# A change to a kernel

A Trainium2 kernel in raw Bass for eight cores. Each change is traced through the code before it is run; then its result is given, and at the end why.

## The inputs

From the reference program:

~~~python
kernel_name = 'mk_recurrent_d1_jaxref_1024_b81198'
def setup_inputs(seed: int = 0):
    np.random.seed(seed)
    _w = jnp.asarray
    def _L0_attn_setup():
        import jax, jax.numpy as jnp
        import numpy as np
        DIM = 1024
        NUM_HEADS = 16
        NUM_KV_HEADS = 2
        HEAD_DIM = DIM // NUM_HEADS
        REPEATS = NUM_HEADS // NUM_KV_HEADS
        WINDOW = 256
        HALF = WINDOW // 2
        BATCH, SEQ = (2, 2048)
        key = jax.random.key(seed)
        ks = jax.random.split(key, 9)
        sc = 1.0 / np.sqrt(DIM)
        return {'x': jax.random.normal(ks[0], (BATCH, SEQ, DIM), jnp.float32), 'Wq': jax.random.normal(ks[1], (DIM, NUM_HEADS * HEAD_DIM), jnp.float32) * sc, 'bq': jax.random.normal(ks[2], (NUM_HEADS * HEAD_DIM,), jnp.float32) * 0.01, 'Wk': jax.random.normal(ks[3], (DIM, NUM_KV_HEADS * HEAD_DIM), jnp.float32) * sc, 'bk': jax.random.normal(ks[4], (NUM_KV_HEADS * HEAD_DIM,), jnp.float32) * 0.01, 'Wv': jax.random.normal(ks[5], (DIM, NUM_KV_HEADS * HEAD_DIM), jnp.float32) * sc, 'bv': jax.random.normal(ks[6], (NUM_KV_HEADS * HEAD_DIM,), jnp.float32) * 0.01, 'Wo': jax.random.normal(ks[7], (DIM, DIM), jnp.float32) * sc, 'bo': jax.random.normal(ks[8], (DIM,), jnp.float32) * 0.01}
    _L0_attn_in = _L0_attn_setup()
    def _L0_ffn_setup():
        import jax, jax.numpy as jnp
        import numpy as np
        B, S, H, E = (2, 8192, 1024, 8)
        SCALE = 0.5
        key = jax.random.key(seed)
        k1, k2 = jax.random.split(key)
        x = jax.random.normal(k1, (B, S, H), dtype=jnp.float32)
        gate_w = jax.random.normal(k2, (E, H), dtype=jnp.float32) * 0.02
        coeff = SCALE * (1.0 + 0.05 * jnp.arange(E, dtype=jnp.float32))
        expert_w = coeff[:, None, None] * jnp.eye(H, dtype=jnp.float32)
        return {'x': x, 'gate_w': gate_w, 'expert_w': expert_w}
    _L0_ffn_in = _L0_ffn_setup()
    _d = {
        "L0_attn_x": _L0_attn_in["x"],
        "L0_attn_Wq": _L0_attn_in["Wq"],
        "L0_attn_bq": _L0_attn_in["bq"],
        "L0_attn_Wk": _L0_attn_in["Wk"],
        "L0_attn_bk": _L0_attn_in["bk"],
        "L0_attn_Wv": _L0_attn_in["Wv"],
        "L0_attn_bv": _L0_attn_in["bv"],
        "L0_attn_Wo": _L0_attn_in["Wo"],
        "L0_attn_bo": _L0_attn_in["bo"],
        "L0_ffn_gate_w": _L0_ffn_in["gate_w"],
        "L0_ffn_expert_w": _L0_ffn_in["expert_w"],
    }
    _x0 = _d["L0_attn_x"]
    _d["L0_attn_x"] = jax.random.normal(jax.random.fold_in(jax.random.key(seed), 1), (2, 8192, 1024), dtype=_x0.dtype)
    del _x0
    return _d
~~~

## The kernel

This version passes the check below. Parts that the changes do not touch are left out, as marked.

~~~python
import numpy as np
import ml_dtypes
from contextlib import ExitStack
import concourse.bass as bass
import concourse.mybir as mybir
from concourse.bass_utils import run_bass_kernel_spmd
from concourse.bass_core_rust import IndirectOffsetOnAxis
F32 = mybir.dt.float32
BF16 = mybir.dt.bfloat16
I32 = mybir.dt.int32
U8 = mybir.dt.uint8
AX = mybir.AxisListType.X
ALU = mybir.AluOpType
AF = mybir.ActivationFunctionType
D = 1024
HB = 8
TC = 2048
TH = 2304
NCH = 18
NT = 16
NE = 8
NEG = -1.0e30
VW = 65
NS = 23
NXR = 5
W_BASE = 8320
def build_program():
    nc = bass.Bass("TRN2", target_bir_lowering=False, dynamic_dma_scratch_size=8192)
    ap = lambda *a, **k: nc.dram_tensor(*a, kind="ExternalInput", **k).ap()
    x_halo = ap("x_halo", [TH, D], F32)
    wq = ap("wq", [D, D], F32)
    wk = ap("wk", [D, 128], F32)
    wv = ap("wv", [D, 136], F32)
    wo = ap("wo", [D, D], F32)
    expert_t = ap("expert_t", [NE, D, D], F32)
    bvr = ap("bvr", [1, 136], F32)
    bor = ap("bor", [128, D], F32)
    edge_r = ap("edge_r", [1, 256], F32)
    consts_bf = ap("consts_bf", [128, 576], BF16)
    consts_f = ap("consts_f", [128, 100], F32)
    xn_d = nc.dram_tensor("xn_d", [TC, D], BF16, kind="Internal").ap()
    g_d = nc.dram_tensor("g_d", [TC + NS * 128, D], BF16, kind="Internal").ap()
    y = nc.dram_tensor("y", [TC, D], F32, kind="ExternalOutput").ap()
    es = ExitStack()
    sb = lambda n, s, dt=F32: es.enter_context(nc.sbuf_tensor(n, s, dt))
    psa = lambda n, s, dt=F32: es.enter_context(nc.psum_tensor(n, s, dt))
    sem = lambda n: es.enter_context(nc.semaphore(n))
    with es:
        W = sb("W", [128, NE * HB * D], BF16)
# ... lines 50 to 53 left out
        x_first = [W[:, 49152 + i * 2048:51200 + i * 2048].bitcast(F32) for i in range(4)]
        x_t = [W[:, t * 2048:(t + 1) * 2048].bitcast(F32) for t in range(NT)]
        g_t = [W[:, 32768 + t * 1024:32768 + (t + 1) * 1024] for t in range(NT)]
        y_t = [W[:, 49152 + i * 2048:49152 + (i + 1) * 2048].bitcast(F32) for i in range(4)]
        X = sb("X", [128, 4096], BF16)
        x_two = [X[:, i * 2048:(i + 1) * 2048].bitcast(F32) for i in range(2)]
        x_ch = [x_first[ch] if ch < 4 else x_two[ch % 2] for ch in range(NCH)]
        bo_b = X[:, 2048:4096].bitcast(F32)
        OT = sb("OT", [128, (2 * NT + 2) * 512], BF16)
        O = [OT[:, (w + 2) * 512:(w + 3) * 512] for w in range(2 * NT)]
        w_k = OT[:, 34 * 512 - 2112:34 * 512 - 1088]
        w_v = OT[:, 34 * 512 - 1088:34 * 512]
        PP = sb("PP", [128, 9216], BF16)
        P = [PP[:, b * 2304:(b + 1) * 2304] for b in range(2)]
        PT = [PP[:, 4608 + b * 2304:4608 + (b + 1) * 2304] for b in range(2)]
        w_o = PP[:, 0:8192]
        KV = sb("KV", [128, TH + NCH * 2 * VW], BF16)
        KT = KV[:, 0:TH]
        V = KV[:, TH:TH + NCH * 2 * VW]
        sg = [KV[:, b * 2048:(b + 1) * 2048].bitcast(F32) for b in range(2)]
        QX = sb("QX", [128, 6144], BF16)
        QT = [QX[:, b * 1024:(b + 1) * 1024] for b in range(2)]
        xnT = [QX[:, 2048 + b * 1024:3072 + b * 1024] for b in range(2)]
        xnbf = [QX[:, 4096 + b * 1024:5120 + b * 1024] for b in range(2)]
        xT = [QX[:, b * 1024:(b + 1) * 1024] for b in range(2)]
        xr = [QX[:, 2048 + b * 1024:3072 + b * 1024] for b in range(3)] + [X[:, b * 1024:(b + 1) * 1024] for b in range(2)]
        Pm = QX[:, 2048:4096]
        wgt = QX[:, 4096:4352].bitcast(F32)
        oh = QX[:, 4352:4480]
        cmp_a = QX[:, 4480:4736]
        cmp_e = QX[:, 4736:4904]
        rs_f = QX[:, 4904:5224].bitcast(F32)
        nch, pre_a, pre_b = rs_f[:, 0:8], rs_f[:, 8:16], rs_f[:, 16:24]
        rank, base, wrap, chk, slot = [rs_f[:, 24 + i * 16:40 + i * 16] for i in range(5)]
        top, top2 = rs_f[:, 104:120], rs_f[:, 120:136]
        ex_f = rs_f[:, 136:160]
        Cm = QX[:, 5224:5992]
        gat_i, sca_i, ex_i = [QX[:, 5992 + i * 48:6040 + i * 48].bitcast(I32) for i in range(3)]
        ids = wgt[:, 0:24]
        padv = wgt[:, 24:48]
        idf = wgt[:, 48:72]
        VO = sb("VO", [128, 1560], BF16)
        VP = [VO[:, b * 780:(b + 1) * 780] for b in range(2)]
        gst = [VO[:, 0:1024], PP[:, 8192:9216]]
        c_bf = sb("c_bf", [128, 576], BF16)
        id_bf, m_e, low, iot = [c_bf[:, i * 128:(i + 1) * 128] for i in range(4)]
        m_m = c_bf[:, 512:576]
        ones = sb("ones", [128, 128], BF16)
# ... lines 102 to 106 left out
        G = sb("G", [128, NT * NE], F32)
# ... lines 108 to 116 left out
        psP = psa("psP", [128, 1024], F32)
        psT = psP[:, :].bitcast(BF16)
        psV = psB[:, 0:512]
        psO = psB[:, 512:1024]
# ... lines 121 to 136 left out
        s_kv = sem("s_kv")
        s_kev = sem("s_kev")
        s_q = sem("s_q")
        s_qt = sem("s_qt")
        s_tr = sem("s_tr")
        s_tb = [sem("s_tb0"), sem("s_tb1")]
        s_vp = sem("s_vp")
        s_S = sem("s_S")
        s_mx = sem("s_mx")
        s_exp = sem("s_exp")
        s_pv = sem("s_pv")
        s_rden = sem("s_rden")
        s_oev = sem("s_oev")
        s_ot = [sem("s_ot0"), sem("s_ot1")]
        s_oh = sem("s_oh")
        s_rank = sem("s_rank")
        s_pc = sem("s_pc")
        s_tab = sem("s_tab")
        s_gidx = sem("s_gidx")
        s_xr = [sem(f"s_xr{i}") for i in range(NXR)]
        s_z = sem("s_z")
        s_zx = sem("s_zx")
        s_g = sem("s_g")
        s_gw = [sem("s_gw0"), sem("s_gw1")]
        s_bo = sem("s_bo")
        s_xt = [sem(f"s_xt{t}") for t in range(NT)]
        s_gt = [sem(f"s_gt{t}") for t in range(NT)]
        s_wo = sem("s_wo")
        s_cb = sem("s_cb")
        s_cm = sem("s_cm")
        s_sum = sem("s_sum")
        s_y = [sem(f"s_y{i}") for i in range(4)]
        NW = 2 * NT
        STEPS = [(T, s) for T in range(-4, 17) for s in range(8)]
        piece = {}
        for T, s in STEPS:
            u, i = 2 * T + s // 4, s % 4
            if s == 0 and 0 <= T + 3 < NCH:
                piece["x", T + 3] = len(piece)
            if i >= 1 and 0 <= u - 1 < NW:
                piece["p", u - 1, i - 1] = len(piece)
        for c in range(NS):
            piece["f", c] = len(piece)
        def wq_half(h, r):
            return w_q[:, r * 4 * D:(r + 1) * 4 * D].rearrange("p (b d) -> p b d", b=4)[:, :, h * 512:(h + 1) * 512]
        def bank(n):
            return (n % 2) * 1024
        def copied(n):
            return s_tb[n % 2], n // 2 + 1
        def stores_of(ch):
            return 16 * ((ch - 1) // 2 + 1)
        def edge_of(ch):
            return 0 if ch == 0 else 2 if ch == NCH - 1 else 1
        def sync_program(E):
            def load_x(ch):
                if ch >= 3:
                    E.wait_ge(s_xn, ch - 2)
                if ch >= 6:
                    E.wait_ge(s_xn, ch - 1)
                E.dma_start(out=x_ch[ch], in_=x_halo[ch * 128:(ch + 1) * 128, :]).then_inc(s_x[ch % 4], 16)
            def store_xn(ch):
                E.wait_ge(s_xn, ch + 1)
                E.dma_start(out=xn_d[(ch - 1) * 128:ch * 128, :], in_=xnbf[ch % 2]).then_inc(s_xw[ch % 2], 16)
            def transpose_heads(w):
                E.wait_ge(s_oev, 2 * w + 2)
                if w >= 2:
                    E.wait_ge(s_ot[w % 2], 16 * (w // 2))
                E.dma_start_transpose(out=OT[:, w * 512:(w + 1) * 512].rearrange("p (c q) -> p c q", c=4),
                                      in_=O[w]).then_inc(s_ot[w % 2], 16)
            for ch in range(4):
                load_x(ch)
            for T in range(-4, 17):
                if 1 <= T + 4 <= 16:
                    store_xn(T + 4)
                if 4 <= T + 7 < NCH and T < -1:
                    load_x(T + 7)
                if 6 <= T + 6 < NCH:
                    load_x(T + 6)
                for w in (2 * T - 2, 2 * T - 1):
                    if 0 <= w < NW:
                        transpose_heads(w)
            def load_xt(t):
                E.dma_start(out=x_t[t], in_=x_halo[128 + t * 128:256 + t * 128, :]).then_inc(s_xt[t], 16)
            def load_gt(t):
                E.dma_start(out=g_t[t], in_=g_d[t * 128:(t + 1) * 128, :]).then_inc(s_gt[t], 16)
            E.wait_ge(s_xn, NCH)
            E.dma_start(out=bo_b, in_=bor).then_inc(s_bo, 16)
            for t in range(NT):
                if t % 4 == 0:
                    E.wait_ge(s_z, 16 + t // 4)
                load_xt(t)
            E.wait_ge(s_gw[0], 16 * ((NS + 1) // 2))
            E.wait_ge(s_gw[1], 16 * (NS // 2))
            for t in range(NT):
                load_gt(t)
        def gpsimd_program(E):
            E.dma_start(out=w_k.rearrange("p (b d) -> p b d", b=HB),
                        in_=wk.rearrange("(b p) d -> p b d", p=128)).then_inc(s_cg, 16)
            E.dma_start(out=w_v.rearrange("p (b d) -> p b d", b=HB),
                        in_=wv.rearrange("(b p) d -> p b d", p=128)).then_inc(s_cg, 16)
            E.dma_start(out=bv_row[:], in_=bvr).then_inc(s_cg, 16)
            E.dma_start(out=edge2[:], in_=edge_r).then_inc(s_cg, 16)
            def ln_apply(ch):
                E.wait_ge(s_rs, ch + 1)
                E.wait_ge(s_tr, piece["x", ch - 2] + 1)
                E.wait_ge(s_xw[ch % 2], stores_of(ch - 2))
                E.tensor_scalar(out=xnbf[ch % 2], in0=x_ch[ch], scalar1=stats2[:, (ch % 2) * 2:(ch % 2) * 2 + 1],
                                scalar2=rstd[:, ch % 2:ch % 2 + 1], op0=ALU.subtract, op1=ALU.mult).then_inc(s_xn, 1)
            def masked_v(t):
                vp = VP[t % 2].rearrange("p (i g k e) -> p i g k e", i=3, g=2, k=2)
                v = V.rearrange("p (c g e) -> p c g e", g=2, e=VW)
# ... lines 248 to 258 left out
            def load_expert(e):
                E.dma_start(out=w_e[e].rearrange("p (b d) -> p b d", b=HB),
                            in_=expert_t[e].rearrange("(b p) d -> p b d", p=128)).then_inc(s_we, 16)
            for T in range(-1, 16):
# ... lines 263 to 268 left out
                if T == 15:
                    E.wait_ge(s_q, 4 * NT)
                    load_expert(7)
            def gather(c):
                if c == 0:
                    E.wait_ge(s_gidx, 1)
                    E.wait_ge(s_xw[0], 128)
                    E.wait_ge(s_xw[1], 128)
                if c >= NXR:
                    E.wait_ge(s_zx, c - NXR + 1)
                E.indirect_dma_start(out=xr[c % NXR], out_offset=None, in_=xn_d,
                                     in_offset=IndirectOffsetOnAxis(gat_i[:, c:c + 1], 0)).then_inc(s_xr[c % NXR], 16)
            def scatter(c):
                E.wait_ge(s_g, c + 1)
                E.indirect_dma_start(out=g_d, out_offset=IndirectOffsetOnAxis(sca_i[:, c:c + 1], 0),
                                     in_=gst[c % 2], in_offset=None).then_inc(s_gw[c % 2], 16)
            def load_wo(kb):
                if kb == 0:
                    E.wait_ge(s_pv, 2 * NW)
                E.dma_start(out=w_o[:, kb * D:(kb + 1) * D], in_=wo[kb * 128:(kb + 1) * 128, :]).then_inc(s_wo_in, 16)
            for c in range(NXR):
                gather(c)
            for c in range(NS):
                if c + NXR < NS:
                    gather(c + NXR)
                scatter(c)
                if 2 <= c < 2 + HB:
                    load_wo(c - 2)
            for t in range(NT):
                E.wait_ge(s_cm, t + 1)
                E.wait_ge(s_xt[t], 16)
                E.tensor_tensor(out=y_t[t % 4], in0=y_t[t % 4], in1=x_t[t], op=ALU.add).then_inc(s_sum, 1)
        def tensor_program(E):
            def ln_transposes(ch):
                n = piece["x", ch]
                E.wait_ge(s_xn, ch + 1)
                if ch == 0:
                    E.wait_ge(s_ca, 32)
                if n >= 2:
                    E.wait_ge(*copied(n - 2))
                for hb in range(HB):
                    ins = E.transpose(psT[:, bank(n) + hb * 128:bank(n) + (hb + 1) * 128],
                                      xnbf[ch % 2][:, hb * 128:(hb + 1) * 128], id_bf)
                ins.then_inc(s_tr, 1)
            def kv_proj(ch):
                xs = xnT[ch % 2]
                inside = (edge2[0:1, 0:128], ones[0:1, :], edge2[0:1, 128:256])[edge_of(ch)]
                E.wait_ge(*copied(piece["x", ch]))
                if ch == 0:
                    E.wait_ge(s_cg, 64)
                if ch >= 3:
                    E.wait_ge(s_qt, 2 * (ch - 2))
                elif ch >= 1:
                    E.wait_ge(s_kev, ch)
                for hb in range(HB):
                    E.matmul(psO[:, 0:128], w_k[:, hb * 128:(hb + 1) * 128], xs[:, hb * 128:(hb + 1) * 128],
                             start=(hb == 0), stop=(hb == HB - 1))
                for hb in range(HB):
                    E.matmul(psO[:, 128:264], xs[:, hb * 128:(hb + 1) * 128], w_v[:, hb * 136:(hb + 1) * 136],
                             start=(hb == 0), stop=False)
                ins = E.matmul(psO[:, 128:264], inside, bv_row[:], start=False, stop=True)
                ins.then_inc(s_kv, 1)
            def q_proj(t, r):
                xs = xnT[(t + 1) % 2]
# ... lines 333 to 338 left out
                for j in (2 * r, 2 * r + 1):
                    out = psO[:, (j % 4) * 128:(j % 4 + 1) * 128]
                    for kb in range(HB):
                        ins = E.matmul(out, w_q[:, kb * D + j * 128:kb * D + (j + 1) * 128],
                                       xs[:, kb * 128:(kb + 1) * 128], start=(kb == 0), stop=(kb == HB - 1))
                ins.then_inc(s_q, 1)
            def scores(w, i):
                k = 4 * w + i
# ... lines 347 to 357 left out
                for g in range(2):
                    edges = psA[:, at + g * 512:at + g * 512 + 288].rearrange("p (c e) -> p c e", e=32)[:, 0:9:8, :]
                    ins = E.matmul(edges, m_e[64 * g:64 * g + 64, :],
                                   m_m[64 * g:64 * g + 64, :].rearrange("p (c e) -> p c e", e=32),
                                   start=False, stop=True, skip_group_check=True)
                ins.then_inc(s_S, 1)
            def probs_transposes(w, third):
                n = piece["p", w, third]
                if third == 0:
                    E.wait_ge(s_exp, 4 * w + 4)
                E.wait_ge(*copied(n - 2))
                for c in range(6):
                    src = (third * 6 + c) * 128
                    ins = E.transpose(psT[:, bank(n) + c * 128:bank(n) + (c + 1) * 128], P[w % 2][:, src:src + 128], id_bf)
                ins.then_inc(s_tr, 1)
            def weighted(w, g):
                t, b = w // 2, w % 2
                if g == 0:
                    E.wait_ge(*copied(piece["p", w, 0]))
                    E.wait_ge(*copied(piece["p", w, 1]))
                    E.wait_ge(s_vp, t + 1)
                else:
                    E.wait_ge(*copied(piece["p", w, 2]))
                if w + g >= 1:
                    E.wait_ge(s_oev, 2 * w + g)
                for c, i, m in ((0, 0, 0), (1, 0, 1), (2, 0, None), (3, 1, 1), (4, 1, None),
                                (5, 2, 1), (6, 2, None), (7, 3, 1), (8, 3, 2)):
                    pt = PT[b][:, g * 1152 + c * 128:g * 1152 + (c + 1) * 128]
                    if m is None:
                        ins = E.matmul(psV[:, i * VW:(i + 2) * VW], pt,
                                       VP[t % 2][:, (i * 2 + g) * 2 * VW:(i * 2 + g + 1) * 2 * VW],
                                       start=False, stop=False, skip_group_check=True)
                    else:
                        o = (t + m) * 2 * VW + g * VW
                        ins = E.matmul(psV[:, i * VW:(i + 1) * VW], pt, V[:, o:o + VW],
                                       start=(c == 0), stop=(c == 8), skip_group_check=True)
                ins.then_inc(s_pv, 1)
            def ranks():
                E.wait_ge(s_oh, 1)
                E.wait_ge(s_qt, 2 * NT)
                E.wait_ge(s_one, 1)
                E.matmul(psO[:, 0:128], low, oh, start=True, stop=False, skip_group_check=True)
                for j in range(1, NT):
                    E.matmul(psO[:, j * NE:128], ones[:], oh[:, 0:128 - j * NE], start=False, stop=False,
                             skip_group_check=True)
                for t in range(NT):
                    ins = E.matmul(psO[:, 128:136], ones[:], oh[:, t * NE:(t + 1) * NE], start=False,
                                   stop=(t == NT - 1), skip_group_check=True)
                ins.then_inc(s_rank, 1)
            def table():
                E.wait_ge(s_pc, 1)
                for t in range(NT):
                    ins = E.matmul(psO[:, 0:48], Pm[:, t * 128:(t + 1) * 128], Cm[:, t * 48:(t + 1) * 48],
                                   start=(t == 0), stop=(t == NT - 1))
                ins.then_inc(s_tab, 1)
            def ffn_transposes(c):
                n = piece["f", c]
                E.wait_ge(s_xr[c % NXR], 16 * (c // NXR + 1))
                E.wait_ge(*copied(n - 2))
                for hb in range(HB):
                    ins = E.transpose(psT[:, bank(n) + hb * 128:bank(n) + (hb + 1) * 128],
                                      xr[c % NXR][:, hb * 128:(hb + 1) * 128], id_bf)
                ins.then_inc(s_tr, 1)
            def load_choice(c):
                reg = E.alloc_register(f"chosen{c}")
                E.reg_load(reg, ex_i[0:1, c:c + 1])
                return reg, E.snap(reg, donate=True, min_val=0, max_val=NE - 1)
            def ffn_matmuls(c, expert):
                z = psA[:, (c % 2) * 1024:(c % 2) * 1024 + 1024]
                E.wait_ge(*copied(piece["f", c]))
                if c == 0:
                    E.wait_ge(s_we, 16 * NE)
                    E.wait_ge(s_exp, 4 * NW)
                if c >= 2:
                    E.wait_ge(s_zx, c - 1)
                first = E.lower_val(expert * 16384)
                for hb in range(HB):
                    for half in range(2):
                        at = (hb * D + half * 512) * 2
                        w = w_bytes[:, bass.ds(expert * 16384 + at, 1024)].bitcast(BF16)
                        reg = E.lower_val(expert * 16384 + (at + W_BASE))
                        assert E.lower_ap(w).regref == reg.name
                        ins = E.matmul(z[:, half * 512:half * 512 + 512], xT[c % 2][:, hb * 128:(hb + 1) * 128], w,
                                       start=(hb == 0), stop=(hb == HB - 1))
                        E.free_register(reg)
                E.free_register(first)
                ins.then_inc(s_z, 1)
            def o_proj(t):
                bank2 = sums[t % 4]
                if t == 0:
                    E.wait_ge(s_wo_in, 16 * HB)
                    E.wait_ge(s_ot[0], 16 * NT)
                    E.wait_ge(s_ot[1], 16 * NT)
                if t == 1:
                    E.wait_ge(*copied(piece["f", NS - 2]))
                    E.wait_ge(*copied(piece["f", NS - 1]))
                if t == 2:
                    E.wait_ge(s_zx, NS)
                if t >= 4:
                    E.wait_ge(s_cb, t - 3)
                for j in range(HB):
                    heads = OT[:, t * D + (j // 4) * 512 + j % 4:t * D + (j // 4) * 512 + 512:4]
                    for hc in range(2):
                        ins = E.matmul(bank2[:, hc * 512:hc * 512 + 512], heads,
                                       w_o[:, j * D + hc * 512:j * D + hc * 512 + 512], start=(j == 0), stop=(j == HB - 1))
                ins.then_inc(s_wo, 1)
            for T, s in STEPS:
                u, i = 2 * T + s // 4, s % 4
                if 0 <= u < NW:
                    scores(u, i)
                if s == 0 and 0 <= T + 3 < NCH:
                    ln_transposes(T + 3)
                if i >= 1 and 0 <= u - 1 < NW:
                    probs_transposes(u - 1, i - 1)
                if i % 2 == 0 and 0 <= u - 2 < NW:
                    weighted(u - 2, i // 2)
                if s == 2 and 0 <= T + 3 < NCH:
                    kv_proj(T + 3)
                if s >= 4 and 0 <= T + 1 < NT:
                    q_proj(T + 1, s - 4)
                if T == 15 and s == 1:
                    ranks()
                if T == 15 and s == 6:
                    table()
            E.wait_ge(s_gidx, 1)
            chosen = load_choice(0)
            ffn_transposes(0)
            for c in range(NS):
                reg, expert = chosen
                if c + 1 < NS:
                    chosen = load_choice(c + 1)
                    ffn_transposes(c + 1)
                ffn_matmuls(c, expert)
                E.free_register(reg)
            for t in range(NT):
                o_proj(t)
        def vector_program(E):
            E.memset(eps_col[:], 1e-5)
            E.memset(ones[:], 1.0).then_inc(s_one, 1)
            E.memset(V.rearrange("p (c e) -> p c e", e=VW)[:, :, VW - 1:VW], 1.0).then_inc(s_one, 1)
            def ln_stats(ch):
                p = ch % 2
                E.wait_ge(s_x[ch % 4], 16 * (ch // 4 + 1))
                if ch >= 2:
                    E.wait_ge(s_xn, ch - 1)
                E.bn_stats(stats6[:, p * 12:p * 12 + 6], x_ch[ch][:, 0:512])
                E.bn_stats(stats6[:, p * 12 + 6:p * 12 + 12], x_ch[ch][:, 512:1024]).then_inc(s_bn, 1)
                E.wait_ge(s_bn, ch + 1)
                E.bn_aggr(stats2[:, p * 2:(p + 1) * 2], stats6[:, p * 12:p * 12 + 12]).then_inc(s_st, 1)
            def ln_apply(ch):
                E.wait_ge(s_rs, ch + 1)
                if ch >= 2:
                    E.wait_ge(s_tr, piece["x", ch - 2] + 1)
                E.tensor_scalar(out=xnbf[ch % 2], in0=x_ch[ch], scalar1=stats2[:, (ch % 2) * 2:(ch % 2) * 2 + 1],
                                scalar2=rstd[:, ch % 2:ch % 2 + 1], op0=ALU.subtract, op1=ALU.mult).then_inc(s_xn, 1)
            def cast_wq(h):
                E.wait_ge(s_wr[2 * h + 1], 16)
                E.tensor_copy(out=wq_half(h, 1), in_=wq_raw[2 * h + 1].rearrange("p (b d) -> p b d", b=4)).then_inc(s_wq[h], 1)
            def q_out(t, h):
                E.wait_ge(s_q, 4 * t + 2 * h + 2)
                E.tensor_tensor(out=QT[t % 2].rearrange("p (b h q j) -> p h b q j", b=4, h=2, q=32, j=4)[:, h],
                                in0=psO.rearrange("p (j b q) -> p b q j", b=4, j=4),
                                in1=bq[:, 4 * h:4 * h + 4].unsqueeze(1).unsqueeze(1).broadcast_to([128, 4, 32, 4]),
                                op=ALU.add).then_inc(s_qt, 1)
            def row_max(w, i):
                k = 4 * w + i
                at = (k % 2) * 1024
                E.wait_ge(s_S, k + 1)
                E.reduce_max(nmx[:, (k % 4) * 2:(k % 4) * 2 + 2],
                             psA[:, at:at + 1024].rearrange("p (a b) -> p a b", a=2)[:, :, 0:288],
                             axis=AX, negate=True).then_inc(s_mx, 1)
            def probs_out(w):
                n = piece["p", w, 0]
                E.wait_ge(s_tr, n + 1)
                if w >= 2:
                    E.wait_ge(s_pv, 2 * (w - 2) + 1)
                E.tensor_copy(out=PT[w % 2][:, 0:768], in_=psT[:, bank(n):bank(n) + 768]).then_inc(s_tb[n % 2], 1)
            def heads_out(w, g):
                acc = psV[:, 0:4 * VW].rearrange("p (s e) -> p s e", e=VW)
                rd = rden[:, g * 4:g * 4 + 4]
                E.wait_ge(s_pv, 2 * w + g + 1)
                E.reciprocal(rd, acc[:, :, VW - 1]).then_inc(s_rden, 1)
                E.wait_ge(s_rden, 2 * w + g + 1)
                E.tensor_tensor(out=O[w].rearrange("p (s g d) -> p g s d", s=4, g=2)[:, g],
                                in0=acc[:, :, 0:VW - 1],
                                in1=rd.unsqueeze(2).broadcast_to([128, 4, VW - 1]), op=ALU.mult).then_inc(s_oev, 1)
            te = lambda a: a.rearrange("p (t e) -> p t e", e=NE)
            def route_choose():
                E.wait_ge(s_kev, NCH)
                E.wait_ge(s_tr, piece["x", NCH - 1] + 1)
                E.wait_ge(s_xw[0], 128)
                E.wait_ge(s_xw[1], 128)
# ... lines 550 to 576 left out
            def route_ranks():
                E.tensor_tensor(out=te(wgt), in0=te(oh), in1=te(psO[:, 0:128]), op=ALU.mult)
                E.drain()
                E.reduce_sum(rank, te(wgt), axis=AX)
                E.drain()
                E.tensor_tensor(out=te(wgt), in0=te(oh), in1=pre_b.unsqueeze(1).broadcast_to([128, NT, NE]), op=ALU.mult)
                E.drain()
                E.reduce_sum(base, te(wgt), axis=AX)
# ... lines 585 to 604 left out
            def route_experts():
                ce = cmp_e.rearrange("p (c e) -> p c e", e=7)
                E.tensor_tensor(out=ce, in0=pre_a[:, 0:7].unsqueeze(1).broadcast_to([128, 24, 7]),
                                in1=rt[:, 40:64].unsqueeze(2).broadcast_to([128, 24, 7]), op=ALU.is_le)
                E.drain()
                E.reduce_sum(ex_f, ce, axis=AX)
                E.drain()
                E.tensor_copy(out=ex_i, in_=ex_f)
            def route_rows():
                E.wait_ge(s_tab, 1)
                E.tensor_scalar(out=padv, in0=rt[:, 40:64], scalar1=128.0, scalar2=rt[:, 81:82], op0=ALU.mult, op1=ALU.add)
                E.drain()
                E.scalar_tensor_tensor(out=padv, in0=psO[:, 0:24], scalar=0.5, in1=padv, op0=ALU.is_lt, op1=ALU.mult)
                E.tensor_scalar(out=idf, in0=psO[:, 0:24], scalar1=128.0, scalar2=-128.0, op0=ALU.mult, op1=ALU.add)
                E.drain()
                E.tensor_tensor(out=ids, in0=idf, in1=psO[:, 24:48], op=ALU.add)
                E.drain()
                E.tensor_scalar(out=gat_i, in0=ids, scalar1=0.0, scalar2=None, op0=ALU.max)
                E.tensor_tensor(out=sca_i, in0=ids, in1=padv, op=ALU.add)
                E.drain()
                E.nop().then_inc(s_gidx, 1)
            def ffn_in(c):
                n = piece["f", c]
                E.wait_ge(s_tr, n + 1)
                if c >= 2:
                    E.wait_ge(s_z, c - 1)
                E.tensor_copy(out=xT[c % 2], in_=psT[:, bank(n):bank(n) + 1024]).then_inc(s_tb[n % 2], 1)
            def ffn_add(c):
                E.wait_ge(s_z, c + 1)
                E.wait_ge(s_xr[c % NXR], 16 * (c // NXR + 1))
                if c >= 2:
                    E.wait_ge(s_g, c - 1)
                E.tensor_tensor(out=sg[c % 2], in0=psA[:, (c % 2) * 1024:(c % 2) * 1024 + 1024], in1=xr[c % NXR],
                                op=ALU.add).then_inc(s_zx, 1)
            def comb_mult(t):
                E.wait_ge(s_wo, t + 1)
                if t == 0:
                    E.wait_ge(s_bo, 16)
                if t >= 4:
                    E.wait_ge(s_y[t % 4], 16 * (t // 4))
                E.tensor_tensor(out=y_t[t % 4], in0=sums[t % 4], in1=bo_b, op=ALU.add).then_inc(s_cb, 1)
                E.wait_ge(s_cb, t + 1)
                E.wait_ge(s_gt[t], 16)
                E.tensor_tensor(out=y_t[t % 4], in0=y_t[t % 4], in1=g_t[t], op=ALU.mult).then_inc(s_cm, 1)
            ln_stats(0)
            ln_stats(1)
            E.wait_ge(s_ca, 32)
# ... lines 652 to 658 left out
            for T, s in STEPS:
# ... lines 660 to 662 left out
                if s == 6 and 0 <= T + 1 < NT:
                    q_out(T + 1, 0)
                if 0 <= u < NW:
                    row_max(u, i)
                if i == 1 and 0 <= u - 2 < NW:
                    heads_out(u - 2, 0)
                if i == 1 and 0 <= u - 1 < NW:
                    probs_out(u - 1)
                if i == 3 and 0 <= u - 2 < NW:
                    heads_out(u - 2, 1)
                if s == 2 and 3 <= T + 4 < NCH:
                    ln_stats(T + 4)
                if T == 14 and s == 7:
                    route_choose()
                if T == 15 and s == 2:
                    route_chunks()
                if T == 15 and s == 3:
                    route_ranks()
                if T == 15 and s == 4:
                    route_slots()
                if T == 15 and s == 5:
                    route_experts()
                if T == 15 and s == 7:
                    route_rows()
            ffn_in(0)
            for c in range(NS):
                if c + 1 < NS:
                    ffn_in(c + 1)
                ffn_add(c)
            for t in range(NT):
                comb_mult(t)
        def scalar_program(E):
            E.dma_start(out=c_bf[:], in_=consts_bf).then_inc(s_ca, 16)
            E.dma_start(out=c_f[:], in_=consts_f).then_inc(s_ca, 16)
            for i in range(4):
                E.dma_start(out=wq_raw[i].rearrange("p (b d) -> p b d", b=4),
                            in_=wq[(i % 2) * 512:(i % 2) * 512 + 512, (i // 2) * 512:(i // 2) * 512 + 512].rearrange(
                                "(b p) d -> p b d", p=128)).then_inc(s_wr[i], 16)
            def cast_wq(h):
                E.wait_ge(s_wr[2 * h], 16)
                E.copy(out=wq_half(h, 0), in_=wq_raw[2 * h].rearrange("p (b d) -> p b d", b=4)).then_inc(s_wq[h], 1)
            def ln_std(ch):
                p = ch % 2
                E.wait_ge(s_st, ch + 1)
                if ch == 0:
                    E.wait_ge(s_one, 1)
                if ch >= 2:
                    E.wait_ge(s_xn, ch - 1)
                E.activation(out=lnv[:, p:p + 1], in_=stats2[:, p * 2 + 1:p * 2 + 2], func=AF.Ln, bias=eps_col[:],
                             scale=1.0).then_inc(s_ln, 1)
                E.wait_ge(s_ln, ch + 1)
                E.activation(out=rstd[:, p:p + 1], in_=lnv[:, p:p + 1], func=AF.Exp, scale=-0.5).then_inc(s_rs, 1)
            def ln_out(ch):
                n = piece["x", ch]
                E.wait_ge(s_tr, n + 1)
                E.copy(out=xnT[ch % 2], in_=psT[:, bank(n):bank(n) + 1024]).then_inc(s_tb[n % 2], 1)
            def kv_out(ch):
                E.wait_ge(s_kv, ch + 1)
                if ch == 0:
                    E.wait_ge(s_bk, 1)
                    E.wait_ge(s_one, 2)
                E.activation(out=KT[:, ch * 128:(ch + 1) * 128], in_=psO[:, 0:128], func=AF.Identity,
                             bias=bk3[:, edge_of(ch):edge_of(ch) + 1], scale=1.0)
                ins = E.copy(out=V[:, ch * 2 * VW:(ch + 1) * 2 * VW].rearrange("p (g e) -> p g e", g=2)[:, :, 0:VW - 1],
                             in_=psO[:, 128:256].rearrange("p (g e) -> p g e", g=2))
                if 1 <= ch <= NT:
                    ins = E.copy(out=G[:, (ch - 1) * NE:ch * NE], in_=psO[:, 256:264])
                ins.then_inc(s_kev, 1)
            def exps(w, i):
                k = 4 * w + i
                at = (k % 2) * 1024
                E.wait_ge(s_mx, k + 1)
                if i == 0 and w >= 2:
                    E.wait_ge(s_tr, piece["p", w - 2, 2] + 1)
                for g in range(2):
                    ins = E.activation(out=P[w % 2][:, g * 1152 + i * 288:g * 1152 + (i + 1) * 288],
                                       in_=psA[:, at + g * 512:at + g * 512 + 288], func=AF.Exp,
                                       bias=nmx[:, (k % 4) * 2 + g:(k % 4) * 2 + g + 1], scale=1.0)
                ins.then_inc(s_exp, 1)
            def probs_out(w, third):
                n = piece["p", w, third]
                E.wait_ge(s_tr, n + 1)
                if w >= 2:
                    E.wait_ge(s_pv, 2 * (w - 2) + 2)
                E.copy(out=PT[w % 2][:, third * 768:(third + 1) * 768],
                       in_=psT[:, bank(n):bank(n) + 768]).then_inc(s_tb[n % 2], 1)
            def ffn_silu(c):
                E.wait_ge(s_zx, c + 1)
                if c == 0:
                    E.wait_ge(s_pv, 2 * NW)
                if c >= 2:
                    E.wait_ge(s_gw[c % 2], 16 * (c // 2))
                E.activation(out=gst[c % 2], in_=sg[c % 2], func=AF.Silu).then_inc(s_g, 1)
            ln_std(0)
            ln_std(1)
            ln_std(2)
            for T, s in STEPS:
                if (T, s) in ((-2, 0), (-1, 2)):
                    cast_wq(T + 2)
                u, i = 2 * T + s // 4, s % 4
                if s == 3 and 0 <= T + 3 < NCH:
                    kv_out(T + 3)
                if i >= 2 and 0 <= u - 1 < NW:
                    probs_out(u - 1, i - 1)
                if 0 <= u < NW:
                    exps(u, i)
                if s == 0 and 0 <= T + 3 < NCH:
                    ln_out(T + 3)
                if s == 4 and 3 <= T + 4 < NCH:
                    ln_std(T + 4)
            for c in range(NS):
                ffn_silu(c)
            for t in range(NT):
                E.wait_ge(s_sum, t + 1)
                E.dma_start(out=y[t * 128:(t + 1) * 128, :], in_=y_t[t % 4]).then_inc(s_y[t % 4], 16)
            for i in range(4):
                E.wait_ge(s_y[i], 16 * (NT // 4))
        with nc.Block() as block:
            @block.sync
            def _(E):
                sync_program(E)
            @block.gpsimd
            def _(E):
                gpsimd_program(E)
            @block.tensor
            def _(E):
                tensor_program(E)
            @block.vector
            def _(E):
                vector_program(E)
            @block.scalar
            def _(E):
                scalar_program(E)
    return nc
def _host_inputs(L0_attn_x, L0_attn_Wq, L0_attn_bq, L0_attn_Wk, L0_attn_bk,
# ... lines 798 to 801 left out
    B, S, _ = x.shape
# ... lines 803 to 805 left out
    shared = {
# ... lines 807 to 812 left out
        "bor": np.tile(np.asarray(L0_attn_bo, f)[None, :], (128, 1)),
# ... lines 814 to 824 left out
    shared["consts_bf"] = np.concatenate(
        [np.eye(128), me, p[:, None] < p[None, :], np.tile(p[None, :], (128, 1)), mm], axis=1).astype(bf)
    row = np.concatenate([8 - np.arange(8), 128 * np.arange(16), 128 * (np.arange(16) + 1), np.arange(24),
                          np.arange(16) + 1]).astype(f)
    route_c = np.concatenate([np.tile(row[None, :], (128, 1)), p[:, None], TC + 128 + p[:, None]], axis=1).astype(f)
# ... lines 830 to 832 left out
    for c in range(8):
# ... lines 834 to 840 left out
        m = dict(shared)
        m["x_halo"] = xh
        m["consts_f"] = np.concatenate([bqc, bkc, np.tile(inside[None, :], (128, 1)), row_sel, route_c], axis=1)
        m["edge_r"] = np.repeat(inside[[0, 2]], 128)[None, :]
        in_maps.append(m)
    return in_maps
def kernel(**inputs):
    in_maps = _host_inputs(**inputs)
    nc = build_program()
    res = run_bass_kernel_spmd(nc, in_maps, core_ids=list(range(8)))
    out = np.empty((2, 8192, D), np.float32)
    for c in range(8):
        b, q = c // 4, c % 4
        out[b, q * TC:(q + 1) * TC] = res.results[c]["y"]
    return out
~~~

## The check

Each version is built for the chip and then run in the instruction-level simulator with its race detector on. The run must end, and the outputs must be finite and agree with the reference within bounds. A version can fail by a data race, a semaphore race, a deadlock, NaN or inf, wrong values, a read of memory that it has not written, or a refusal by the build. The simulator fills memory that was never written with NaN and refuses most reads of bytes that still belong to an earlier tile.

## Change 1, to the kernel above

~~~diff
--- before.py
+++ after.py
@@ -22,7 +22,7 @@
 NEG = -1.0e30
 VW = 65
 NS = 23
-NXR = 5
+NXR = 4
 W_BASE = 8320
 def build_program():
     nc = bass.Bass("TRN2", target_bir_lowering=False, dynamic_dma_scratch_size=8192)
@@ -75,8 +75,8 @@
         QT = [QX[:, b * 1024:(b + 1) * 1024] for b in range(2)]
         xnT = [QX[:, 2048 + b * 1024:3072 + b * 1024] for b in range(2)]
         xnbf = [QX[:, 4096 + b * 1024:5120 + b * 1024] for b in range(2)]
-        xT = [QX[:, b * 1024:(b + 1) * 1024] for b in range(2)]
-        xr = [QX[:, 2048 + b * 1024:3072 + b * 1024] for b in range(3)] + [X[:, b * 1024:(b + 1) * 1024] for b in range(2)]
+        xT = [QX[:, b * 1024:(b + 1) * 1024] for b in range(2)] + [X[:, 1024:2048]]
+        xr = [QX[:, 2048 + b * 1024:3072 + b * 1024] for b in range(3)] + [X[:, 0:1024]]
         Pm = QX[:, 2048:4096]
         wgt = QX[:, 4096:4352].bitcast(F32)
         oh = QX[:, 4352:4480]
@@ -154,6 +154,7 @@
         s_tab = sem("s_tab")
         s_gidx = sem("s_gidx")
         s_xr = [sem(f"s_xr{i}") for i in range(NXR)]
+        s_xT = [sem(f"s_xT{i}") for i in range(3)]
         s_z = sem("s_z")
         s_zx = sem("s_zx")
         s_g = sem("s_g")
@@ -175,8 +176,6 @@
                 piece["x", T + 3] = len(piece)
             if i >= 1 and 0 <= u - 1 < NW:
                 piece["p", u - 1, i - 1] = len(piece)
-        for c in range(NS):
-            piece["f", c] = len(piece)
         def wq_half(h, r):
             return w_q[:, r * 4 * D:(r + 1) * 4 * D].rearrange("p (b d) -> p b d", b=4)[:, :, h * 512:(h + 1) * 512]
         def bank(n):
@@ -215,16 +214,20 @@
                 for w in (2 * T - 2, 2 * T - 1):
                     if 0 <= w < NW:
                         transpose_heads(w)
-            def load_xt(t):
-                E.dma_start(out=x_t[t], in_=x_halo[128 + t * 128:256 + t * 128, :]).then_inc(s_xt[t], 16)
             def load_gt(t):
                 E.dma_start(out=g_t[t], in_=g_d[t * 128:(t + 1) * 128, :]).then_inc(s_gt[t], 16)
             E.wait_ge(s_xn, NCH)
             E.dma_start(out=bo_b, in_=bor).then_inc(s_bo, 16)
-            for t in range(NT):
-                if t % 4 == 0:
-                    E.wait_ge(s_z, 16 + t // 4)
-                load_xt(t)
+            def ffn_transpose(c):
+                E.wait_ge(s_xr[c % NXR], 16 * (c // NXR + 1))
+                if c == 0:
+                    E.wait_ge(s_q, 4 * NT)
+                if c >= 3:
+                    E.wait_ge(s_z, c - 2)
+                E.dma_start_transpose(out=xT[c % 3].rearrange("p (c q) -> p c q", c=HB),
+                                      in_=xr[c % NXR]).then_inc(s_xT[c % 3], 16)
+            for c in range(NS):
+                ffn_transpose(c)
             E.wait_ge(s_gw[0], 16 * ((NS + 1) // 2))
             E.wait_ge(s_gw[1], 16 * (NS // 2))
             for t in range(NT):
@@ -410,21 +413,13 @@
                     ins = E.matmul(psO[:, 0:48], Pm[:, t * 128:(t + 1) * 128], Cm[:, t * 48:(t + 1) * 48],
                                    start=(t == 0), stop=(t == NT - 1))
                 ins.then_inc(s_tab, 1)
-            def ffn_transposes(c):
-                n = piece["f", c]
-                E.wait_ge(s_xr[c % NXR], 16 * (c // NXR + 1))
-                E.wait_ge(*copied(n - 2))
-                for hb in range(HB):
-                    ins = E.transpose(psT[:, bank(n) + hb * 128:bank(n) + (hb + 1) * 128],
-                                      xr[c % NXR][:, hb * 128:(hb + 1) * 128], id_bf)
-                ins.then_inc(s_tr, 1)
             def load_choice(c):
                 reg = E.alloc_register(f"chosen{c}")
                 E.reg_load(reg, ex_i[0:1, c:c + 1])
                 return reg, E.snap(reg, donate=True, min_val=0, max_val=NE - 1)
             def ffn_matmuls(c, expert):
                 z = psA[:, (c % 2) * 1024:(c % 2) * 1024 + 1024]
-                E.wait_ge(*copied(piece["f", c]))
+                E.wait_ge(s_xT[c % 3], 16 * (c // 3 + 1))
                 if c == 0:
                     E.wait_ge(s_we, 16 * NE)
                     E.wait_ge(s_exp, 4 * NW)
@@ -437,7 +432,7 @@
                         w = w_bytes[:, bass.ds(expert * 16384 + at, 1024)].bitcast(BF16)
                         reg = E.lower_val(expert * 16384 + (at + W_BASE))
                         assert E.lower_ap(w).regref == reg.name
-                        ins = E.matmul(z[:, half * 512:half * 512 + 512], xT[c % 2][:, hb * 128:(hb + 1) * 128], w,
+                        ins = E.matmul(z[:, half * 512:half * 512 + 512], xT[c % 3][:, hb * 128:(hb + 1) * 128], w,
                                        start=(hb == 0), stop=(hb == HB - 1))
                         E.free_register(reg)
                 E.free_register(first)
@@ -449,8 +444,7 @@
                     E.wait_ge(s_ot[0], 16 * NT)
                     E.wait_ge(s_ot[1], 16 * NT)
                 if t == 1:
-                    E.wait_ge(*copied(piece["f", NS - 2]))
-                    E.wait_ge(*copied(piece["f", NS - 1]))
+                    E.wait_ge(s_oev, 2 * NW)
                 if t == 2:
                     E.wait_ge(s_zx, NS)
                 if t >= 4:
@@ -481,12 +475,10 @@
                     table()
             E.wait_ge(s_gidx, 1)
             chosen = load_choice(0)
-            ffn_transposes(0)
             for c in range(NS):
                 reg, expert = chosen
                 if c + 1 < NS:
                     chosen = load_choice(c + 1)
-                    ffn_transposes(c + 1)
                 ffn_matmuls(c, expert)
                 E.free_register(reg)
             for t in range(NT):
@@ -623,12 +615,6 @@
                 E.tensor_tensor(out=sca_i, in0=ids, in1=padv, op=ALU.add)
                 E.drain()
                 E.nop().then_inc(s_gidx, 1)
-            def ffn_in(c):
-                n = piece["f", c]
-                E.wait_ge(s_tr, n + 1)
-                if c >= 2:
-                    E.wait_ge(s_z, c - 1)
-                E.tensor_copy(out=xT[c % 2], in_=psT[:, bank(n):bank(n) + 1024]).then_inc(s_tb[n % 2], 1)
             def ffn_add(c):
                 E.wait_ge(s_z, c + 1)
                 E.wait_ge(s_xr[c % NXR], 16 * (c // NXR + 1))
@@ -684,10 +670,7 @@
                     route_experts()
                 if T == 15 and s == 7:
                     route_rows()
-            ffn_in(0)
             for c in range(NS):
-                if c + 1 < NS:
-                    ffn_in(c + 1)
                 ffn_add(c)
             for t in range(NT):
                 comb_mult(t)
@@ -772,6 +755,10 @@
                     ln_std(T + 4)
             for c in range(NS):
                 ffn_silu(c)
+                if 15 <= c < 19:
+                    E.wait_ge(s_z, c + 1)
+                    for t in range(4 * (c - 15), 4 * (c - 14)):
+                        E.dma_start(out=x_t[t], in_=x_halo[128 + t * 128:256 + t * 128, :]).then_inc(s_xt[t], 16)
             for t in range(NT):
                 E.wait_ge(s_sum, t + 1)
                 E.dma_start(out=y[t * 128:(t + 1) * 128, :], in_=y_t[t % 4]).then_inc(s_y[t % 4], 16)
~~~

### Trace

1. The diff, in order.
- `NXR` goes from 5 to 4, so there are four `xr` slots and four `s_xr` semaphores.
- `xT` gains a third slot, `X[:,1024:2048]`. `xr` is now `QX[:,2048:5120]` as three slots plus `X[:,0:1024]`.
- New `s_xT[0..2]`; the `piece["f", c]` entries go.
- SP: `load_xt` is removed and `ffn_transpose(c)`, a DMA transpose from `xr[c%4]` to `xT[c%3]`, is added for 23 chunks.
- PE: `ffn_transposes` is removed; `ffn_matmuls` waits on `s_xT` and reads `xT[c%3]`; `o_proj(1)` waits on `s_oev` instead of the two copies.
- DVE: `ffn_in` is removed.
- ACT: `load_xt` moves into the `ffn_silu` loop, for c = 15 to 18.

2. Layout of the transpose. The PE form gave `xT[p, hb*128+q] = xr[q, hb*128+p]`. The DMA form views the output as `[128, 8, 128]` with the input `[128, 1024]`. This is the shape pattern of `transpose_heads` (`c=4`, 512 columns) with twice the blocks. There, `o_proj` needs block c to hold columns c*128 onward, transposed. The result is the same, so `ffn_matmuls` finds contraction rows on partitions as before. It is bf16, SBUF to SBUF, issued from SP, with 128 partitions, which the Trainium skill's DMA page permits.

3. Do two transposing streams overlap? The Trainium skill's DMA page says that transposes in flight from different streams corrupt silently. Every `dma_start_transpose` printed is on SP: first the heads, then the chunks. The GpSimd gathers are plain indirect copies. There is one stream only.

4. Alignment. The same page asks for 32-byte aligned SBUF. Slots are 2048 bytes apart, so only the base of `QX` matters. `KV` is 4644 elements, 9288 bytes, which is not a multiple of 32. Whether `QX` starts on a 32-byte boundary depends on the allocator's padding, which no printed line gives. This remains a risk, not a finding.

5. First write of `xT[0]` and `xT[1]`: these bytes are `QT[0]` and `QT[1]`. `scores(31,3)` reads `QT[1]` at T=15, s=7, after `table()` at s=6. Can the transpose of chunk 1 overtake it? Chunk 1 waits `s_xr[1]` at 16, which comes from `gather(1)`, behind `s_gidx`. That is raised in `route_rows` on DVE at (15,7), and in that same step `row_max(31,3)` comes earlier and waits `s_S` at 128. `s_S` 128 is raised by the last matmul of `scores(31,3)`, and PE matmuls complete in program order. All `QT` reads are therefore over. The wait `s_q` at 64 for c=0 is additional.

6. First write of `xT[2]`, `X[:,1024:2048]`: it belonged to `x_two[0]`, last used by chunk 16. SP waits `s_xn` at `NCH` before the loop, so the readers in both `ln_apply` routines are done. `bo_b` takes `X[:,2048:4096]`, disjoint. `xr[3]` takes `X[:,0:1024]`; its gather follows `s_gidx`, and `route_choose` on that path waits both `s_xw` at 128, whose last stores need every normalised chunk but 17. Chunk 17 lies in `x_two[1]`, and chunk 16 is the last in `X[:,0:2048]`.

7. Reuse of `xT`. Chunk 3 goes to slot 0 after `s_z` at 1, so matmul 0 has finished. Chunk 10 goes to slot 1 after `s_z` at 8, so matmul 7 is over. Chunk 22 goes to slot 1 after `s_z` at 20, so matmul 19 is over. The matching waits are 16*(c//3+1): 16, 32 for c=3, 64 for c=10, 128 for c=22 (its eighth use). Only one transfer per semaphore is in flight, because c+3 needs matmul c, which needed the transfer of c. No count can be met by the wrong increments.

8. Reuse of `xr`. `gather(4)` waits `s_zx` at 1: `ffn_add(0)` has read `xr[0]`. Has the DMA transpose of chunk 0 finished reading too? `ffn_add(0)` waited `s_z` at 1, and matmul 0 waited `s_xT[0]` at 16, the full completion. So yes. At the end, `gather(22)` waits `s_zx` at 19, which covers chunk 18, slot 2. `s_xr[2]` reaches 16*6 = 96, which both SP and DVE expect for c=22. SP's wait for the older value precedes the transpose that led to that `s_zx`.

9. Cycles between queues. Chunk c needs `gather(c)`, which needs add c-4; transpose c needs matmul c-3; matmul c needs add c-2; add c needs silu c-2; silu c needs scatter c-2. GpSimd issues `gather(c+4)` before `scatter(c)`: it needs add c, which needs gather c, matmul c and silu c-2, and so no scatter later than scatter c-4. Every dependency goes to a lower chunk or to an earlier stage of the same chunk. ACT's new wait `s_z` at c+1 follows `s_zx` at c+1, already met.

10. The moved `load_xt`. At c=15 it waits `s_z` at 16 and writes `x_t[0..3]`, `W[:,0:8192]`, expert 0. At c=18 it waits 19 and writes `x_t[12..15]`, expert 3. These are the former thresholds 16 + t//4. With 2048 rows, experts 0..k take at most 16+k chunks, so matmuls that use them are over. `s_xt[t]` still has one transfer, and GpSimd still waits 16. The ACT DMA is a plain copy.

11. Waits lost with the removed blocks. PE lost `s_xr`, which SP now holds upstream of `s_xT`. DVE lost `s_tr` and `s_z`, used only for `xT`. `o_proj(1)` lost the copies of the last `psP` pieces. The definition of `sums` is left out. If its second member is `psP`, the last content is the transposes of `p(31,*)`, and PE waited on the copies of all three in `weighted(31,*)`. If it is `psB`, `s_oev` at 64 and `s_gidx` cover its readers. Either way it is free.

12. Does a remaining line still use a removed name? `ffn_in`, `ffn_transposes` and `piece["f"]` have no printed user left. `s_tb` counts for x and p pieces keep their numbering, as the f pieces were numbered last.

13. Weighing. No race, cycle or unwritten read follows from the printed lines. The riskiest new access is the DMA write of `xT[1]` over `QT[1]`, closed by `E.wait_ge(s_S, k + 1)` in `row_max(31,3)` ahead of `s_gidx`. The alignment of `QX` for the transpose is the remaining doubt. The forecast is that this version passes.

Verdict before the run: it passes the check (chance of passing: 80 in 100).

### Result

The version passed the check. It also gave the right result on a Trainium2 chip.

## Why change 1 passed

A near version failed with a data race:

~~~text
RaceCondition: Serialization hazard (transpose DMA then transpose DMA): the earlier instruction completes at semaphore $137 >= 256 and engine Activation has only waited for $137 >= 176 when the current instruction issues; two descriptor streams (different issuing engines or SWDGE queues) may have crossbar transposes in flight at the same time. On trn2 both complete with status ok while whole source rows can land in the wrong columns of both destinations. Make that engine wait for the value the earlier instruction completes at, its full completion count: a smaller count, or waiting only until the earlier instruction has issued, is not enough.
Earlier instruction:
[cut]
~~~

From that version to this one:

~~~diff
--- before.py
+++ after.py
@@ -215,14 +215,18 @@
                     if 0 <= w < NW:
                         transpose_heads(w)
-            def load_xt(t):
-                E.dma_start(out=x_t[t], in_=x_halo[128 + t * 128:256 + t * 128, :]).then_inc(s_xt[t], 16)
             def load_gt(t):
                 E.dma_start(out=g_t[t], in_=g_d[t * 128:(t + 1) * 128, :]).then_inc(s_gt[t], 16)
             E.wait_ge(s_xn, NCH)
             E.dma_start(out=bo_b, in_=bor).then_inc(s_bo, 16)
-            for t in range(NT):
-                if t % 4 == 0:
-                    E.wait_ge(s_z, 16 + t // 4)
-                load_xt(t)
+            def ffn_transpose(c):
+                E.wait_ge(s_xr[c % NXR], 16 * (c // NXR + 1))
+                if c == 0:
+                    E.wait_ge(s_q, 4 * NT)
+                if c >= 3:
+                    E.wait_ge(s_z, c - 2)
+                E.dma_start_transpose(out=xT[c % 3].rearrange("p (c q) -> p c q", c=HB),
+                                      in_=xr[c % NXR]).then_inc(s_xT[c % 3], 16)
+            for c in range(NS):
+                ffn_transpose(c)
             E.wait_ge(s_gw[0], 16 * ((NS + 1) // 2))
             E.wait_ge(s_gw[1], 16 * (NS // 2))
@@ -750,18 +754,10 @@
                 if s == 4 and 3 <= T + 4 < NCH:
                     ln_std(T + 4)
-            def ffn_transpose(c):
-                E.wait_ge(s_xr[c % NXR], 16 * (c // NXR + 1))
-                if c == 0:
-                    E.wait_ge(s_q, 4 * NT)
-                if c >= 3:
-                    E.wait_ge(s_z, c - 2)
-                E.dma_start_transpose(out=xT[c % 3].rearrange("p (c q) -> p c q", c=HB),
-                                      in_=xr[c % NXR]).then_inc(s_xT[c % 3], 16)
-            for c in range(3):
-                ffn_transpose(c)
             for c in range(NS):
-                if c + 3 < NS:
-                    ffn_transpose(c + 3)
                 ffn_silu(c)
+                if 15 <= c < 19:
+                    E.wait_ge(s_z, c + 1)
+                    for t in range(4 * (c - 15), 4 * (c - 14)):
+                        E.dma_start(out=x_t[t], in_=x_halo[128 + t * 128:256 + t * 128, :]).then_inc(s_xt[t], 16)
             for t in range(NT):
                 E.wait_ge(s_sum, t + 1)
~~~

The weakest place is the hand-over from head transposes to chunk transposes. `transpose_heads` runs on SP, each parity of `s_ot` taking 16 transposes and ending at 16*16 = 256. `ffn_transpose` now also issues from SP, through `for c in range(NS):` in `sync_program`.

The Trainium skill's DMA page decides the case. Transposes issued from SP form one stream and those from ACT another. Two streams in flight together can corrupt both destinations silently, so the later stream must first wait for the earlier one's full count.

In the near version the same function stood in `scalar_program`. Its waits (`s_xr`, `s_q`, `s_z`) cover operands; none is on `s_ot`. The message says Activation had waited for $137 only to 176 when 256 was needed. It is cut before the instructions, but the printed lines name them. The earlier one is a last head transpose: of the semaphores that transposes raise, only `s_ot` reaches 256, as no `s_xT` goes past 16*8 = 128. The current one is a chunk transpose, the only kind that `scalar_program` issues. PE waits for `s_ot` only in `o_proj(0)`, after every chunk.

Moving the issue to SP removes the second stream. The plain `x_halo` loads that moved to ACT do not transpose, and the skill says that a transpose beside ordinary DMAs needs nothing. The version passed the check and gave the right result on the chip.

The trace in hindsight. The forecast was right. Step 3 decided it: "There is one stream only" is the property that the near version lacked. Step 13 named the write over `QT[1]` as the riskiest access instead, but step 3 had already closed the hand-over that the near version broke. One remark is false, without effect on the verdict: step 4 says that "only the base of `QX` matters", but `xT[2]` and `xr[3]` lie in `X`, so the base of `X` has to be aligned too. Step 5's read of `QT[1]` rests partly on left-out lines of `scores`, and step 11 on the left-out definition of `sums`. Step 4's open doubt about the 32-byte start is settled for this build, for `QX` and `X` alike: it was accepted, and the chip gave right values.

To carry over. When a change adds DMA transposes to a kernel that already issues some, list the issuing engine of each; transposes from a second engine need the earlier stream's full completion count before the first of them, even where their buffers are disjoint.
